# A change to a kernel

A Trainium2 kernel in raw Bass. Each change is traced through the code before it is run; then its result is given, and at the end why.

## The inputs

The reference program's inputs, by name, type and shape:

~~~text
x: float32 [6250, 256]
src: int32 [206250]
dst: int32 [206250]
edge_type_8: int32 [206250]
L0_gnn_weights: float32 [3, 8, 256, 256]
L0_gnn_roots: float32 [3, 256, 256]
L0_gnn_biases: float32 [3, 256]
L0_mix_ln1_g: float32 [256]
L0_mix_ln1_b: float32 [256]
L0_mix_Wx: float32 [256, 256]
L0_mix_bx: float32 [256]
L0_mix_Wq: float32 [32, 4]
L0_mix_Wk: float32 [32, 4]
L0_mix_Wv: float32 [32, 32]
L0_mix_Wo: float32 [256, 256]
L0_mix_bo: float32 [256]
L0_mix_ln2_g: float32 [256]
L0_mix_ln2_b: float32 [256]
L0_mix_W1: float32 [256, 1024]
L0_mix_b1: float32 [1024]
L0_mix_W2: float32 [1024, 256]
L0_mix_b2: float32 [256]
L0_ffn_router_w: float32 [8, 256]
L0_ffn_w1: float32 [8, 256, 256]
L0_ffn_b1: float32 [8, 256]
L0_ffn_w2: float32 [8, 256, 256]
L0_ffn_b2: float32 [8, 256]
~~~

## The kernel

This version passes the check below. Parts that the changes do not touch are left out, as marked.

~~~python
import numpy as np
import concourse.bass as bass
from concourse import mybir
from concourse.alu_op_type import AluOpType as ALU
from contextlib import ExitStack
FP32 = mybir.dt.float32
I32 = mybir.dt.int32
U32 = mybir.dt.uint32
U8 = mybir.dt.uint8
ACT = mybir.ActivationFunctionType
AX = mybir.AxisListType
EPS = 1e-5
WIN = 125
WIN_A = 112
TILE = 128
TILES = 4
RING = 8
STATIC = 7
# ... lines 19 to 28 stand in the diff
    R = t["L0_gnn_weights"].shape[1]
    ROWS = R + 1
    K = D // 128
    NW = nodes // WIN
    assert nodes % WIN == 0 and NW % 2 == 0 and NW % LN1 == 0
    body_edges = TILE * TILES * RING
    BODIES = -(-edges // body_edges)
    CHUNKS = BODIES * RING
    UNITS = CHUNKS
    FILLED = -(-edges // (TILE * TILES))
    LAST_CHUNKS = FILLED - (BODIES - 1) * RING
    NT = CHUNKS * TILES
    TB = -(-NT // 128)
    full_tiles = edges // TILE
    rest = edges - full_tiles * TILE
    full_blocks = full_tiles // 128
    last_rows = full_tiles - full_blocks * 128
    H, DH = 8, 32
    KR = t["L0_mix_Wq"].shape[1]
    HK = H * KR
    FF = t["L0_mix_W1"].shape[1]
    FJ = FF // 128
    E = t["L0_ffn_w1"].shape[0]
    PADDED = 1 << 20
    GROUP = TURNS * RING
# ... lines 54 to 61 stand in the diff
    ROW_BYTES = 4 * D
    assert nodes * R * ROW_BYTES < 1 << 31 and ROW_BYTES & (ROW_BYTES - 1) == 0
    QK = 4 * KR
    BDW = 2 * QK + 128
    table = [nc.dram_tensor(f"table{l}", [nodes * R, D], FP32).ap() for l in range(3)]
    table_nodes = [a.rearrange("(n r) d -> n (r d)", r=R) for a in table]
# ... lines 68 to 74 stand in the diff
            return ctx.enter_context(nc.sbuf_tensor(name, shape, dt))
        def sem(name):
            return ctx.enter_context(nc.semaphore(name))
        ident = sb("ident", [128, 128])
        iota_win = sb("iota_win", [128, 2 * WIN])
        win_base = sb("win_base", [128, NW])
        neg_half = sb("neg_half", [WIN, 1])
        zero_col = sb("zero_col", [128, 1])
        act_warm = sb("act_warm", [128, 1])
        ones_row = sb("ones_row", [HK, WIN])
        head_mask = sb("head_mask", [HK, D])
        iota_e = sb("iota_e", [WIN, E])
        gather_idx = sb("gather_idx", [128, TB * 128], I32)
# ... lines 88 to 94 stand in the diff
        bias_bc = sb("bias_bc", [WIN, 3, D])
        y_stage = [sb(f"y_stage{i}", [WIN, ROWS * D]) for i in range(2)]
        x_in = [sb(f"x_in{i}", [WIN, D]) for i in range(2)]
        xn_rows = [sb(f"xn_in{i}", [128, D]) for i in range(2)]
        xn_in = [a[0:WIN, :] for a in xn_rows]
        base_in = [sb(f"base_in{i}", [WIN, D]) for i in range(2)]
        hT_rows = [sb(f"hT{i}", [128, K, 128]) for i in range(2)]
        hT = [a[:, :, 0:WIN] for a in hT_rows]
        h_sum = sb("h_sum", [WIN, D])
        xhat = sb("xhat", [WIN, D])
        xhatT = sb("xhatT", [128, K, WIN])
        xnT = sb("xnT", [128, K, WIN])
        x_bufs = [*x_in, *base_in]
        stats = sb("stats", [WIN, 6])
        mv = sb("mv", [WIN, 2])
        stats0 = sb("stats0", [WIN, 6])
        mv0 = [sb(f"mv0_{i}", [WIN, 2]) for i in range(2)]
        rstd = [sb(f"rstd{i}", [WIN, 1]) for i in range(2)]
        ln1_mv = sb("ln1_mv", [WIN, NW, 2])
        ln1_scale = sb("ln1_scale", [WIN, NW])
        ln1_shift = sb("ln1_shift", [WIN, NW])
        Wx = sb("Wx", [128, K, D])
        Wo = sb("Wo", [128, K, D])
        Wqkv = sb("Wqkv", [128, BDW])
        NV = 5 * K + FJ + 2 * E * K
        vectors = sb("vectors", [128, NV])
        cols = vectors[:, 0:5 * K].rearrange("p (i k) -> p i k", k=K)
        b1_col = vectors[:, 5 * K:5 * K + FJ]
        b1e = vectors[:, 5 * K + FJ:5 * K + FJ + E * K].rearrange("p (e k) -> p e k", k=K)
        rwT = vectors[:, 5 * K + FJ + E * K:NV].rearrange("p (e k) -> p k e", k=K)
        mix_bc = sb("mix_bc", [WIN, 2, D])
        qk_all = sb("qk_all", [WIN, NW * K, 2 * QK])
        kexp = sb("kexp", [WIN, NW, HK])
        vector_rows = kexp.rearrange("p w j -> p (w j)")[0:NV, 0:128]
        VW = D + 1
        big_cols = max(NW * VW, 4 * E * D + K * FF + FJ * D)
        big = sb("big", [128, big_cols])
        v_all = big[0:WIN, 0:NW * VW].rearrange("p (w d) -> p w d", d=VW)
        w1e = big[:, 0:K * E * D].rearrange("p (e k d) -> p e k d", e=E, k=K)
        w2e = big[:, K * E * D:2 * K * E * D].rearrange("p (e k d) -> p e k d", e=E, k=K)
        moe_cols = 2 * K * E * D
        W1 = big[:, moe_cols:moe_cols + K * FF].rearrange("p (k f) -> p k f", k=K)
        W2 = big[:, moe_cols + K * FF:moe_cols + K * FF + FJ * D].rearrange("p (j d) -> p j d", j=FJ)
        b2e = sb("b2e", [E, D])
        kmax_part = sb("kmax_part", [WIN, HK])
        kmax = sb("kmax", [HK, 1])
        kdiag = sb("kdiag", [HK, HK])
        kv_recip = sb("kv_recip", [HK, 1])
        kvT = sb("kvT", [128, K, HK])
        kvWo = sb("kvWo", [HK, D])
        q_cur = sb("q_cur", [WIN, HK])
        qT = sb("qT", [HK, WIN])
        fx = sb("fx", [WIN, D])
        r0 = [sb(f"r0_{i}", [WIN, D]) for i in range(2)]
        gT = sb("gT", [128, FJ, WIN])
        GB = FJ // K
        gT_flat = gT.rearrange("p j n -> p (j n)")
        xmT = gT[:, 0:K, :]
        root0 = gT_flat[:, K * WIN:K * WIN + K * D].rearrange("p (k d) -> p k d", k=K)
        qk_max = gT[0:WIN, :, :].rearrange("p j n -> p (j n)")[:, 0:NW * K * 4].rearrange("p (n h) -> p n h", h=4)
        qk_sum = qk_max
        kv_scaled = fx[0:HK, :]
        kv = r0[0][0:HK, :]
        res_win = sb("res_win", [WIN, D])
        small = sb("small", [WIN, 16])
        newton = sb("newton", [WIN, 5])
        top8 = sb("top8", [WIN, 8])
        top8_idx = sb("top8_idx", [WIN, 8], U32)
        top_idx = sb("top_idx", [WIN, 2])
        probs = sb("probs", [WIN, E])
        pick = sb("pick", [WIN, 2, E])
        combine = sb("combine", [WIN, E])
        combT = sb("combT", [E, WIN])
        acc = r0
        NB_INTS = NW + 3
        LAST, MORE, PASSES, FREES = 0, NW, 2 * NW, 2 * NW + 1
        bounds = sb("bounds", [1, 2 * NW + 2], I32)
        bounds_f = sb("bounds_f", [NW, 8])
        bounds_row = qk_all[0:1, :, :].rearrange("p a b -> p (a b)")[:, 0:7 * NB_INTS].rearrange("p (i n) -> p i n", i=7)
        PREP = TB * 128
        prep_i = big[:, 0:PREP].bitcast(I32)
        prep_f = big[:, PREP:2 * PREP]
        prep_d = big[:, 2 * PREP:3 * PREP].bitcast(I32)
        prep_df = big[:, 3 * PREP:4 * PREP]
        prep_t = big[:, 4 * PREP:5 * PREP].bitcast(I32)
# ... lines 180 to 182 left out
        assert 3 * ordC <= RING * TILES * D
        order_a = ring[:, 0:ordC].bitcast(I32)
        order_b = ring[:, ordC:2 * ordC].bitcast(I32)
# ... lines 186 to 238 left out
        gathered = [[sem(f"gathered{s}_{h}") for h in range(TILES // HALF)] for s in range(RING)]
        halves_ready = sem("halves_ready")
        rows_whole = sem("rows_whole")
        rows_kept = sem("rows_kept")
        rows_read = sem("rows_read")
# ... lines 244 to 308 left out
        def read_int(eng, at, top):
            ap = bounds[0:1, bass.ds(at, 1)] if not isinstance(at, int) else bounds[0:1, at:at + 1]
            return eng.value_load(ap, min_val=0, max_val=top)
        PREP_AT, ROWS_AT = 10, 11
        BOUNDS_AT = ROWS_AT + TB + 2
        LAST_TOP = (UNITS - 1) * NW
        MORE_TOP = 3 * NW * UNITS + 1
        def window(w):
            return (w, w % 2, w // 2)
        def products_before(phase, w):
            return w * 4 if phase == 0 else 4 * NW + ((phase - 1) * NW + w) * 5
        def dve_blocks_before(phase, w):
            return w if phase == 0 else NW + ((phase - 1) * NW + w) * 2
        def windows(eng, body, tail):
            last = None
            for w in range(NW):
                cur = window(w)
                body(cur, last)
                last = cur
            tail(last)
        ORDERS = [(1, 0, 2, 3)] + [(1, 0, 4, 2, 3)] * 2
        BANK = [(ps_y[0], ps_y[1], ps_b, ps_c)] + [(ps_y[0], ps_y[1], ps_y[0], ps_y[1], ps_y[1])] * 2
        @block.sync
        def _(sp):
            for i in range(1, 4):
                sp.dma_start(x_bufs[i][:, :], t["x"][i * WIN:(i + 1) * WIN, :]).then_inc(x0_loaded[i], 16)
            sp.wait_ge(x0_loaded[3], 16)
            for b in range(4):
                sp.wait_ge(W0_loaded[b], 16 * K)
            def behind_block(w):
                sp.wait_ge(y_done, 4 * (w + 1))
            sp.wait_ge(prep_zeroed, 1)
            for i, (name, dst) in enumerate((("src", prep_i), ("edge_type_8", prep_t), ("dst", prep_d))):
                behind_block(1 + i)
                a = t[name]
                v = dst[:, 0:TB * 128].rearrange("p (b f) -> p b f", f=128)
                if full_blocks:
                    sp.dma_start(v[:, 0:full_blocks, :], a[0:full_blocks * 128 * TILE]
                                 .rearrange("(b p f) -> p b f", p=128, f=TILE)).then_inc(edges_loaded, 16)
                sp.dma_start(v[0:last_rows, full_blocks, :],
                             a[full_blocks * 128 * TILE:full_tiles * TILE]
                             .rearrange("(p f) -> p f", f=TILE)).then_inc(edges_loaded, 16)
                sp.dma_start(v[last_rows:last_rows + 1, full_blocks, 0:rest],
                             a[full_tiles * TILE:edges].rearrange("(p f) -> p f", p=1)).then_inc(edges_loaded, 16)
            a = t["dst"]
            behind_block(4)
            whole_a = a.rearrange("(p f) -> p f", p=SP_)
            for p0, p1 in spread_rows(SP_):
                sp.dma_start(order_a[p0:p1, :], whole_a[p0:p1, :]).then_inc(edges_loaded, 16)
            behind_block(5)
            whole_b = a[1:1 + (SP_ - 1) * ordC].rearrange("(p f) -> p f", p=SP_ - 1)
            for p0, p1 in spread_rows(SP_ - 1):
                sp.dma_start(order_b[p0:p1, :], whole_b[p0:p1, :]).then_inc(edges_loaded, 16)
            sp.dma_start(order_b[SP_ - 1:SP_, 0:ordC - 1], a[1 + (SP_ - 1) * ordC:edges]
                         .rearrange("(p f) -> p f", p=1)).then_inc(edges_loaded, 16)
            sp.wait_ge(consts_made, 5)
            n_mix = 0
            def mix(dst, src):
                nonlocal n_mix
                n_mix += 1
                if n_mix % 2:
                    behind_block(5 + n_mix // 2)
                sp.dma_start(dst, src).then_inc(mix_loaded, 16)
            mix(root0, t["L0_gnn_roots"][0].rearrange("(k p) e -> p k e", p=128))
            mix(Wx[:, :, :], t["L0_mix_Wx"].rearrange("(k p) e -> p k e", p=128))
            mix(Wo[:, :, :], t["L0_mix_Wo"].rearrange("(k p) e -> p k e", p=128))
            for i, name in enumerate(("ln1_g", "ln1_b", "bx", "ln2_g", "ln2_b")):
                mix(vector_rows[i * K:(i + 1) * K, :], t["L0_mix_" + name].rearrange("(k p) -> k p", p=128))
            at = 5 * K + FJ
            mix(vector_rows[5 * K:at, :], t["L0_mix_b1"].rearrange("(j p) -> j p", p=128))
            mix(vector_rows[at:at + E * K, :], t["L0_ffn_b1"].rearrange("e (k p) -> (e k) p", p=128))
            mix(vector_rows[at + E * K:NV, :], t["L0_ffn_router_w"].rearrange("e (k p) -> (e k) p", p=128))
            mix(mix_bc[:, 0, :], t["L0_mix_bo"].unsqueeze(0).broadcast_to([WIN, D]))
            mix(mix_bc[:, 1, :], t["L0_mix_b2"].unsqueeze(0).broadcast_to([WIN, D]))
            for j in range(4):
                mix(Wqkv[j * DH:(j + 1) * DH, j * KR:(j + 1) * KR], t["L0_mix_Wq"])
                mix(Wqkv[j * DH:(j + 1) * DH, QK + j * KR:QK + (j + 1) * KR], t["L0_mix_Wk"])
                mix(Wqkv[j * DH:(j + 1) * DH, 2 * QK + j * DH:2 * QK + (j + 1) * DH], t["L0_mix_Wv"])
            mix(b2e[:, :], t["L0_ffn_b2"])
            assert n_mix == N_MIX
            for l in range(3):
                behind_block(24 + 2 * l)
# ... lines 391 to 414 stand in the diff
                sp.wait_ge(slots_free, chunk + 1)
                c = (OWN % RING + 1) * TILES
                sp.dma_start(ring[:, (c - OWN_TILES) * D:c * D], own_tiles[:, :]).then_inc(own_landed, 16)
            for l in range(3):
                for i in range(2):
                    sp.wait_ge(table_stored[i], stored_before(l + 1, 0, i))
                with sp.Fori(0, passes) as p:
                    round_ = sp.snap(passes * l + p)
                    before = [sp.snap(round_ * (of_slot * 16 * HALF) + 16 * HALF) for of_slot in (BODIES, BODIES - 1)]
# ... lines 424 to 433 stand in the diff
                            own = turn == TURNS - 1
                            fewer = [sp.snap(group * (TURNS * 16 * HALF - 16 * n) + b + (turn * 16 * HALF - 16 * n * own))
                                     for n, b in zip(OWN_IN_HALF, before_fewer)]
                            for s in range(RING):
                                for h in range(TILES // HALF):
                                    if s == OWN % RING and OWN_IN_HALF[h]:
                                        sp.wait_ge(gathered[s][h], fewer[h])
                                        if own:
                                            sp.wait_ge(own_landed, done)
# ... lines 443 to 453 stand in the diff
                                sp.wait_ge(gathered[s][h], sp.snap(before[0] + (BODIES - 1) * 16 * HALF))
                            sp.sem_inc(halves_ready, 1)
        @block.gpsimd
        def _(pool):
            lo = full_blocks * 128
            nc.gpsimd.memset(prep_i[:, lo:TB * 128], 0)
            nc.gpsimd.memset(prep_t[:, lo:TB * 128], 0)
            nc.gpsimd.memset(order_b[:, ordC - 1:ordC], PADDED)
            nc.gpsimd.memset(prep_d[:, lo:TB * 128], PADDED).then_inc(prep_zeroed, 1)
            nc.gpsimd.memset(ident[:], 1.0).then_inc(consts_made, 1)
            pool.wait_ge(consts_made, 1)
            nc.gpsimd.affine_select(out=ident[:], in_=ident[:], compare_op=ALU.is_equal, fill=0.0,
                                    base=0, pattern=[[-1, 128]], channel_multiplier=1).then_inc(consts_made, 1)
            nc.gpsimd.iota(iota_win[:, :], pattern=[[1, 2 * WIN]], base=0, channel_multiplier=0,
                           allow_small_or_imprecise_dtypes=True)
            nc.gpsimd.iota(win_base[:, :], pattern=[[WIN, NW]], base=0, channel_multiplier=0,
                           allow_small_or_imprecise_dtypes=True)
            nc.gpsimd.iota(iota_e[:, :], pattern=[[1, E]], base=0, channel_multiplier=0,
                           allow_small_or_imprecise_dtypes=True)
            nc.gpsimd.iota(thresholds[:, :], pattern=[[0, 1]], base=WIN, channel_multiplier=WIN,
                           allow_small_or_imprecise_dtypes=True)
            nc.gpsimd.memset(neg_half[:], -0.5)
            for i in range(2):
                nc.gpsimd.memset(xn_rows[i][:, :], 0.0)
            nc.gpsimd.memset(zero_col[:], 0.0)
            nc.gpsimd.memset(ones_row[:], 1.0)
            nc.gpsimd.memset(ones_col[:], 1.0)
            nc.gpsimd.memset(Wqkv[:], 0.0)
            nc.gpsimd.memset(head_mask[:], 1.0).then_inc(consts_made, 1)
            pool.wait_ge(consts_made, 3)
            mask = head_mask[:, :].rearrange("p (h d) -> p h d", h=H)
            nc.gpsimd.affine_select(out=mask, in_=mask, compare_op=ALU.is_ge, fill=0.0,
                                    base=0, pattern=[[-KR, H], [0, DH]], channel_multiplier=1).then_inc(consts_made, 1)
            pool.wait_ge(consts_made, 4)
            nc.gpsimd.affine_select(out=mask, in_=mask, compare_op=ALU.is_ge, fill=0.0,
                                    base=KR - 1, pattern=[[KR, H], [0, DH]], channel_multiplier=-1).then_inc(consts_made, 1)
            def ln1_scales(turn):
                c0, c1 = (turn - 1) * LN1, turn * LN1
                pool.wait_ge(ln1_vars, turn)
                nc.gpsimd.tensor_tensor(ln1_scale[:, c0:c1], ln1_mv[:, c0:c1, 1],
                                        neg_half[:, :].broadcast_to([WIN, LN1]), ALU.pow).then_inc(ln1_scaled, 1)
            pool.wait_ge(consts_made, 5)
            for w in range(NW):
                pool.wait_ge(var_ready, w + 1)
                nc.gpsimd.tensor_tensor(rstd[w % 2][:, :], mv0[w % 2][:, 1:2], neg_half[:, :],
                                        ALU.pow).then_inc(rstd_ready, 1)
                if w > LN1 and w % LN1 == 1:
                    ln1_scales(w // LN1)
            ln1_scales(NW // LN1)
            pool.wait_ge(bounds_done, 1)
            passes = read_int(pool, PASSES, NW)
            pool.wait_ge(prep_ev, 2 * TB + 1)
            for l in range(3):
                for i in range(2):
                    pool.wait_ge(table_stored[i], stored_before(l + 1, 0, i))
                with pool.Fori(0, passes) as p:
                    before = pool.snap((passes * l + p) * CHUNKS)
                    for chunk in range(CHUNKS):
                        s = chunk % RING
                        if chunk >= CHUNKS - RING + LAST_CHUNKS:
                            continue
                        pool.wait_ge(slots_free, before + (chunk + 1))
                        apart(pool)
                        for j in range(TILES):
                            if chunk < GROUPS * GROUP and chunk % GROUP == OWN and j >= TILES - OWN_TILES:
                                continue
                            c = s * TILES + j
                            tile = chunk * TILES + j
                            n = min(TILE, edges - tile * TILE)
                            assert n > 0
                            nc.gpsimd.indirect_dma_start(
                                ring[0:n, c * D:(c + 1) * D], None, table[l],
                                bass.IndirectOffsetOnAxis(ap=gather_idx[0:n, tile:tile + 1].bitcast(U32), axis=0)
                                ).then_inc(gathered[s][j // HALF], 16)
        @block.scalar
        def _(act):
            def evac_y(phase, win, blocks):
                w, parity, turn = win
                T = w + phase * NW
                if 0 in blocks and not (phase == 0 and isinstance(w, int) and w < 2):
# ... lines 534 to 538 left out
            def store_y(phase, win):
# ... lines 540 to 543 left out
                for p0, p1 in ((0, WIN_A), (WIN_A, WIN)):
                    act.dma_start(table_nodes[phase][bass.ds(w * WIN + p0, p1 - p0), :],
# ... lines 546 to 576 left out
            def rows(a, w):
                return a[bass.ds(w * WIN, WIN), :]
# ... lines 579 to 619 left out
            def phase1(cur, prev):
# ... lines 621 to 626 left out
                nc.scalar.activation(xhat[:, :], xn_in[parity][:, :], ACT.Identity,
                                     scale=ln1_scale[:, bass.ds(w, 1)],
                                     bias=ln1_shift[:, bass.ds(w, 1)]).then_inc(xhat_ready, 1)
# ... lines 630 to 645 left out
            def projections(w):
# ... lines 647 to 652 left out
                nc.scalar.copy(v_all[:, bass.ds(w, 1), 0:D].rearrange("p w (c d) -> p (w c) d", c=K),
# ... lines 654 to 676 left out
            def copy_q(w):
                nc.scalar.copy(q_cur[:, :].rearrange("p (c j) -> p c j", c=K),
                               qk_all[:, bass.ds(w * K, K), 0:QK]).then_inc(q_ready, 1)
# ... lines 680 to 794 left out
        def _(dve):
# ... lines 796 to 806 left out
            def rsqrt(chain, done, var):
# ... lines 808 to 811 left out
                chain(nc.vector.tensor_scalar(bits.bitcast(I32), v.bitcast(I32), 1, None,
                                              ALU.logical_shift_right), done)
                chain(nc.vector.tensor_scalar(y.bitcast(I32), bits.bitcast(I32), -1.0, float(0x5F3759DF),
# ... lines 815 to 859 left out
            def unit_tables():
# ... lines 861 to 866 left out
                for at, values, whole in ((LAST, last_units, all_last), (MORE, more_of, all_more)):
                    once(nc.vector.tensor_scalar(values, values, regular, None, ALU.mult))
                    nc.vector.scalar_tensor_tensor(out=bounds[0:1, at:at + NW], in0=whole, scalar=general,
# ... lines 870 to 937 left out
            frees_left = dve.snap(read_int(dve, FREES, NW))
            def whole_number(reg, top):
                return dve.snap(reg, min_val=0, max_val=top)
            def onehots(out, n, nodes, col, count):
                return nc.vector.tensor_tensor(
                    out, targets[:, bass.ds(col, count)].unsqueeze(2).broadcast_to([128, count, n]),
# ... lines 944 to 947 left out
            def unit(l, w, i):
                if i == STATIC - 1:
                    more_units(l, w)
                k = (l * NW + w) * STATIC + i
                if i == STATIC - 1:
                    pos = dve.snap(read_int(dve, LAST + w, LAST_TOP))
                    dve.reg_mov(start, pos)
                else:
                    pos = dve.snap(whole_number(start, LAST_TOP) + i)
                col = dve.snap((pos % UNITS) * TILES)
                if k >= STATIC:
                    dve.wait_ge(onehot_used, k - (STATIC - 1))
                if i == FIRST or (i == 0 and w == 0):
                    dve.wait_ge(nodes_moved, l * NW + w + 1)
                ahead = i < FIRST and w > 0
                onehots(onehot[i][:, :, :], WIN, nodes_next[(w - 1) % 2] if ahead else nodes_now[w % 2], col,
                        TILES).then_inc(onehot_ready, 1)
            def more_units(l, w):
                first = dve.snap(whole_number(start, LAST_TOP) + (STATIC - 1))
                with dve.Fori(first, dve.snap(first + read_int(dve, MORE + w, UNITS))) as pos:
                    n = whole_number(done, MORE_TOP)
                    col = dve.snap((pos % UNITS) * TILES)
                    for h in range(2):
                        dve.wait_ge(more_used[h], n)
                        apart(dve)
                        onehots(onehot_more[h][:, :, :], WIN, nodes_now[w % 2],
                                dve.snap(col + h * HALF), HALF).then_inc(more_ready[h], 1)
                    dve.reg_mov(done, dve.snap(n + 1))
            def summing(l, w):
                if l:
                    dve.wait_ge(base_loaded[w % 2], 16 * ((l - 1) * (NW // 2) + w // 2 + 1))
                dve.wait_ge(onehot_used, (l * NW + w + 1) * STATIC)
                if 1 <= l * NW + w <= 2 * NW:
                    dve.wait_ge(tr_done, l * NW + w)
                nc.vector.tensor_tensor(h_sum[:, :], ps_out[w % 2][0:WIN, 0:D],
                                        base_in[w % 2][:, :] if l else bias_bc[:, 0, :], ALU.add).then_inc(summed, 1)
            def layer_begun(l):
                dve.reg_mov(start, 0)
                set_nodes(0)
                for i in range(FIRST):
                    unit(l, 0, i)
            def layer(l, body, tail):
                def units(w):
                    def step(*which):
                        for i in which:
                            unit(l, w, i)
                            if i == STATIC - 1 and w + 1 < NW:
                                first_units(w + 1)
                    return step
                def first_units(w):
                    for i in range(FIRST):
                        unit(l, w, i)
                if l != 1:
                    layer_begun(l)
                for w in range(NW):
                    prev = window(w - 1) if w else None
                    if prev:
                        summing(l, w - 1)
                        set_nodes(w)
                    body(window(w), prev, units(w))
                summing(l, NW - 1)
                tail(window(NW - 1))
            def free_rest():
                with dve.Fori(0, frees_left) as _:
                    dve.sem_inc(slots_free, 1)
            def phase1(cur, prev, step):
                w = cur[0]
                step(3, 4, 5)
                if prev:
                    evac_y(1, prev, 1)
                step(6)
                if prev:
                    evac_y(1, prev, 4)
                if w < NW - 1:
                    take_qk(w)
            def take_qk(w):
                dve.wait_ge(qkv_done, w + 1)
                dve.wait_ge(v_copied, w + 1)
                nc.vector.tensor_copy(qk_all[:, w * K:(w + 1) * K, :],
                                      ps_c[0:WIN, 0:K * BDW].rearrange("p (c d) -> p c d", c=K)[:, :, 0:2 * QK]
                                      ).then_inc(qk_copied, 1)
            def phase1_tail(win):
                evac_y(1, win)
# ... lines 1031 to 1037 stand in the diff
            dve.wait_ge(v_copied, NW)
            q4 = qk_all[:, :, 0:QK].rearrange("p n (h r) -> p n h r", r=KR)
            qmax_b = qk_max[:, :, :].unsqueeze(3).broadcast_to([WIN, NW * K, 4, KR])
            once(nc.vector.tensor_reduce(qk_max[:, :, :], q4, axis=AX.X, op=ALU.max))
            nc.vector.tensor_tensor(q4, q4, qmax_b, ALU.subtract).then_inc(mid_dve, 1)
            k_by_col = qk_all[:, :, QK:2 * QK].rearrange("p (w c) j -> p c j w", c=K)
            nc.vector.tensor_reduce(kmax_part[:, :].rearrange("p (c j) -> p c j", c=K), k_by_col,
                                    axis=AX.X, op=ALU.max).then_inc(mid_ops, 1)
            dve.wait_ge(mid_pe, 1)
            once(nc.vector.tensor_reduce(kmax[:, :], ps_a[0:HK, 0:WIN], axis=AX.X, op=ALU.max))
            nc.vector.tensor_scalar(kdiag[:, :], ident[0:HK, 0:HK], kmax[:, :], None, ALU.mult).then_inc(mid_ops, 1)
            dve.wait_ge(mid_pe, 2)
            kb = ps_b[0:WIN, 0:HK].rearrange("p (c j) -> p c j", c=K)
            for c in range(K):
                last = nc.vector.tensor_tensor(
                    kexp[:, :, c * QK:(c + 1) * QK],
                    qk_all[:, :, QK:2 * QK].rearrange("p (w c) j -> p w c j", c=K)[:, :, c, :],
                    kb[:, c, :].unsqueeze(1).broadcast_to([WIN, NW, QK]), ALU.subtract)
            last.then_inc(mid_dve, 1)
            dve.wait_ge(mid_act, 1)
            once(nc.vector.tensor_reduce(qk_sum[:, :, :], q4, axis=AX.X, op=ALU.add))
            once(nc.vector.reciprocal(qk_sum[:, :, :], qk_sum[:, :, :]))
            nc.vector.tensor_tensor(q4, q4, qk_sum[:, :, :].unsqueeze(3).broadcast_to([WIN, NW * K, 4, KR]),
                                    ALU.mult).then_inc(mid_dve, 1)
            dve.wait_ge(mid_pe, 3)
            once(nc.vector.reciprocal(kv_recip[:, :], ps_c[0:HK, D:VW]))
            once(nc.vector.tensor_scalar(kv_scaled[:, :], ps_c[0:HK, 0:D], kv_recip[:, :], None, ALU.mult))
            nc.vector.tensor_tensor(kv[:, :], kv_scaled[:, :], head_mask[:, :], ALU.mult).then_inc(mid_ops, 1)
            dve.wait_ge(mid_pe, 4)
            nc.vector.tensor_copy(kvT[:, :, :], ps_a[:, 0:K * HK].rearrange("p (k j) -> p k j", k=K)).then_inc(mid_ops, 1)
            dve.wait_ge(mid_pe, 5)
            nc.vector.tensor_copy(kvWo[:, :], ps_b[0:HK, 0:D]).then_inc(mid_ops, 1)
            def phase2(cur, prev, step):
                w, parity, turn = cur
                step(3, 4, 5)
                if prev:
                    evac_y(2, prev, 1)
                step(6)
                if prev:
                    evac_y(2, prev, 4)
                if w < NW - 1:
                    attended(cur)
                if prev and w < NW - 1:
                    residual(prev)
            def attended(cur):
                w, parity, turn = cur
                done = w * P2_CHAIN + NW * S_CHAIN
                chain = Chain(dve_chain, dve)
                dve.wait_ge(xn_loaded[parity], turn * 16 + (16 + 16 * (NW // 2)))
                dve.wait_ge(x_loaded[parity], turn * 16 + 16)
                chain(nc.vector.tensor_tensor(fx[:, :], xn_in[parity][:, :], mix_bc[:, 0, :], ALU.add), done)
                dve.wait_ge(attn_done, w + 1)
                chain(nc.vector.tensor_tensor(fx[:, :], ps_a[0:WIN, 0:D], fx[:, :], ALU.add), done)
                chain(nc.vector.bn_stats(stats[:, :], fx[:, :]), done)
                apart(dve)
                chain(nc.vector.bn_aggr(mv[:, :], stats[:, :]), done)
                rsqrt(chain, done, mv[:, 1:2])
                nc.vector.tensor_scalar(xhat[:, :], fx[:, :], mv[:, 0:1], newton[:, 2:3],
                                        ALU.subtract, ALU.mult).then_inc(xhat_ready, 1)
                chain(nc.vector.scalar_tensor_tensor(out=r0[parity][:, :], in0=fx[:, :], scalar=0.5,
                                                     in1=x_in[parity][:, :], op0=ALU.add, op1=ALU.add), done)
                chain(nc.vector.tensor_tensor(r0[parity][:, :], r0[parity][:, :], mix_bc[:, 1, :], ALU.add), done)
                assert chain.n == P2_CHAIN, chain.n
            def residual(win):
                w, parity, _ = win
                if not (isinstance(w, int) and w == 0):
                    dve.wait_ge(res_stored, w * 16)
                dve.wait_ge(ffo_done, w + 1)
                nc.vector.tensor_tensor(res_win[:, :], ps_tr[0:WIN, D:2 * D], r0[parity][:, :], ALU.add).then_inc(res_ready, 1)
            def phase2_tail(win):
                evac_y(2, win)
                free_rest()
                attended(win)
                residual(window(win[0] - 1))
                residual(win)
            layer(1, phase2, phase2_tail)
            def layer_out(cur):
                w, parity, turn = cur
                done = w * P3_CHAIN + NW * (S_CHAIN + P2_CHAIN)
                chain = Chain(dve_chain, dve)
# ... lines 1118 to 1201 left out
        def _(pe):
# ... lines 1203 to 1218 left out
            def firsts_to_blocks():
                pe.wait_ge(prep_ev, 2 * TB)
                firsts = targets[0:1, 0:NT].rearrange("p (c j) -> p c j", j=TILES)[:, :, 0]
# ... lines 1222 to 1275 left out
            passes = pe.snap(read_int(pe, PASSES, NW))
            landed = None
            def whole_number(reg, top):
                return pe.snap(reg, min_val=0, max_val=top)
            def add_tile(w, lhsT, slot, j, first=False, last=False):
                return nc.tensor.matmul(ps_out[w % 2][0:WIN, 0:D], lhsT,
                                        ring[:, bass.ds(slot + j * D, D)], start=first, stop=last)
            def unit(l, w, i):
# ... lines 1284 to 1287 left out
                pos = pe.snap(whole_number(start, LAST_TOP) + (0 if last else i))
                slot = pe.snap((pos % RING) * (TILES * D))
# ... lines 1290 to 1292 left out
                for j in range(TILES):
                    if j % HALF == 0:
                        pe.wait_ge(halves_ready, pos * (TILES // HALF) + landed + j // HALF)
                    mm = add_tile(w, onehot[i][:, j, :], slot, j, i == 0 and j == 0, last and j == TILES - 1)
# ... lines 1297 to 1299 left out
            def more_units(l, w):
                first = pe.snap(whole_number(start, LAST_TOP) + (STATIC - 1))
                with pe.Fori(first, pe.snap(first + read_int(pe, MORE + w, UNITS))) as pos:
                    n = whole_number(done, MORE_TOP)
                    slot = pe.snap((pos % RING) * (TILES * D))
                    for h in range(2):
                        pe.wait_ge(halves_ready, pos * (TILES // HALF) + landed + h)
# ... lines 1307 to 1312 left out
                    pe.reg_mov(done, pe.snap(n + 1))
            def layer_begun(l):
                nonlocal landed
                landed = pe.snap(passes * (l * CHUNKS * (TILES // HALF)) + 1)
# ... lines 1317 to 1574 left out
def kernel(**inputs):
# ... lines 1576 to 1579 left out
    for name, value in inputs.items():
        a = np.ascontiguousarray(value)
        arrays[f"in_{name}_dram"] = a
        t[name] = nc.dram_tensor(f"in_{name}_dram", a.shape, mybir.dt.from_np(a.dtype), kind="ExternalInput").ap()
    t["out"] = nc.dram_tensor(_OUT, arrays["in_x_dram"].shape, FP32, kind="ExternalOutput").ap()
# ... lines 1585 to 1587 left out
~~~

## The check

Each version is built for the chip and then run in the instruction-level simulator with its race detector on. The run must end, and the outputs must be finite and agree with the reference within bounds. A version can fail by a data race, a semaphore race, a deadlock, NaN or inf, wrong values, a read of memory that it has not written, or a refusal by the build. The simulator fills memory that was never written with NaN and refuses most reads of bytes that still belong to an earlier tile.

## Change 1, to the kernel above

~~~diff
--- before.py
+++ after.py
@@ -19,10 +19,12 @@
 FIRST = 3
 HALF = 2
 LN1 = 5
-TURNS = 2
-OWN_TILES = 1
-ROWS_A_HALF = 5
+TURNS = 5
+OWN_TILES = 3
+FETCHES = 70
+COPY_AHEAD = 6
 ROWS_A_LOAD = 16
+ROWS_A_LINE = 32
 def gps_program(nc, t):
     nodes, D = t["x"].shape
     edges = t["src"].shape[0]
@@ -54,8 +56,7 @@
     GROUPS = (BODIES - 1) // TURNS
     OWN = GROUP - 1
     OWN_ROWS = OWN_TILES * TILE
-    FETCHES = -(-OWN_ROWS // ROWS_A_HALF)
-    COPY_AT = 2 * GROUP - 4
+    COPY_AT = 2 * GROUP - COPY_AHEAD
     assert FETCHES <= COPY_AT - 1 and 1 <= OWN_TILES <= TILES and TURNS > 1
     assert GROUPS * TURNS == BODIES - 1
     OWN_IN_HALF = [max(0, min(HALF, OWN_TILES - TILES + (h + 1) * HALF)) for h in range(TILES // HALF)]
@@ -68,7 +69,7 @@
     base_dram = [nc.dram_tensor(f"base{l}", [nodes, D], FP32).ap() for l in (1, 2)]
     xn_dram = nc.dram_tensor("xn_scratch", [nodes, D], FP32).ap()
     res_dram = nc.dram_tensor("res_scratch", [nodes, D], FP32).ap()
-    own_rows = nc.dram_tensor("own_rows", [GROUPS, OWN_ROWS], I32).ap()
+    own_rows = nc.dram_tensor("own_rows", [GROUPS + 1, OWN_ROWS], I32).ap()
     with ExitStack() as ctx:
         ctx.enter_context(nc.allow_non_contiguous_dma(reason="a few vectors go to a feature a partition"))
         def sb(name, shape, dt=FP32):
@@ -88,7 +89,7 @@
         targets = sb("targets", [128, TB * 128])
         ring = sb("ring", [128, RING * TILES * D])
         own_tiles = sb("own_tiles", [TILE, OWN_TILES * D])
-        rows_now = sb("rows_now", [1, OWN_ROWS], I32)
+        rows_now = sb("rows_now", [OWN_ROWS // ROWS_A_LINE, ROWS_A_LINE], I32)
         onehot = [sb(f"onehot{i}", [128, TILES, WIN]) for i in range(STATIC)]
         onehot_more = [sb(f"onehot_more{i}", [128, HALF, WIN]) for i in range(2)]
         W = sb("W", [128, K, ROWS * D])
@@ -391,24 +392,30 @@
                 sp.dma_start(bias_bc[:, l, :], t["L0_gnn_biases"][l:l + 1, :].broadcast_to([WIN, D])
                               ).then_inc(gnn_bias_loaded, 16)
             sp.wait_ge(rows_whole, 1)
-            for g in range(GROUPS):
-                tile = (g * GROUP + OWN + 1) * TILES - OWN_TILES
+            for g in range(GROUPS + 1):
+                tile = (g % GROUPS * GROUP + OWN + 1) * TILES - OWN_TILES
                 b, p = tile // 128, tile % 128
                 sp.dma_start(own_rows[g:g + 1, :].rearrange("o (j r) -> (o j) r", j=OWN_TILES),
                              prep_t[p:p + OWN_TILES, b * 128:(b + 1) * 128]).then_inc(rows_kept, 16)
-            sp.wait_ge(rows_kept, 16 * GROUPS)
+            sp.wait_ge(rows_kept, 16 * (GROUPS + 1))
             sp.wait_ge(bounds_done, 1)
             passes = read_int(sp, PASSES, NW)
             at_byte = [sp.alloc_register(f"at_byte{i}") for i in range(ROWS_A_LOAD)]
             table_bytes = [a.rearrange("(o n) d -> o (n d)", o=1).bitcast(U8) for a in table]
             def fetch_row(l, r):
-                if r % ROWS_A_LOAD == 0:
-                    sp.load(at_byte, rows_now[0:1, r:r + ROWS_A_LOAD])
+                j, p = r // TILE, r % TILE
+                line, at = r // ROWS_A_LINE, r % ROWS_A_LINE
+                if at % ROWS_A_LOAD == 0:
+                    sp.load(at_byte, rows_now[line:line + 1, at:at + ROWS_A_LOAD])
                 byte = bass.RuntimeValue.of_register_unchecked(at_byte[r % ROWS_A_LOAD]
                                                                ).with_bounds(min_val=0, max_val=(nodes * R - 1) * ROW_BYTES)
-                j, p = r // TILE, r % TILE
                 sp.dma_start(own_tiles[p:p + 1, j * D:(j + 1) * D].bitcast(U8),
                              table_bytes[l][:, bass.ds(byte, ROW_BYTES)]).then_inc(rows_landed, 16)
+            def rows_before(at):
+                return min(at, FETCHES) * OWN_ROWS // FETCHES
+            def read_rows(group):
+                sp.dma_start(rows_now[:, :], own_rows[bass.ds(group, 1), :].rearrange("o (j r) -> (o j) r", r=ROWS_A_LINE)
+                             ).then_inc(rows_read, 16)
             def own_to_ring(chunk):
                 sp.wait_ge(rows_landed, 16 * OWN_ROWS)
                 sp.sem_clear(rows_landed)
@@ -424,10 +431,10 @@
                     chunks = sp.snap(round_ * CHUNKS)
                     before_fewer = [sp.snap(round_ * ((BODIES - 1) * 16 * HALF - 16 * own * GROUPS) + 16 * HALF)
                                     for own in OWN_IN_HALF]
+                    read_rows(0)
                     with sp.Fori(0, GROUPS) as group:
-                        sp.dma_start(rows_now[:, :], own_rows[bass.ds(group, 1), :]).then_inc(rows_read, 16)
+                        sp.wait_ge(rows_read, sp.snap((round_ * (GROUPS + 1) + group) * 16 + 16))
                         done = sp.snap((round_ * GROUPS + group) * 16 + 16)
-                        sp.wait_ge(rows_read, done)
                         at = 0
                         for turn in range(TURNS):
                             landed = [sp.snap(group * (TURNS * 16 * HALF) + n + turn * (16 * HALF)) for n in before]
@@ -443,11 +450,13 @@
                                     else:
                                         sp.wait_ge(gathered[s][h], landed[s >= LAST_CHUNKS])
                                     sp.sem_inc(halves_ready, 1)
-                                    for r in range(at * ROWS_A_HALF, min((at + 1) * ROWS_A_HALF, OWN_ROWS)):
+                                    for r in range(rows_before(at), rows_before(at + 1)):
                                         fetch_row(l, r)
                                     at += 1
                                     if at == COPY_AT:
                                         own_to_ring(sp.snap(group * GROUP + chunks + OWN))
+                                    if at == FETCHES:
+                                        read_rows(sp.snap(group + 1))
                     for s in range(RING):
                         for h in range(TILES // HALF):
                             if s < LAST_CHUNKS:
@@ -1031,7 +1040,7 @@
                 free_rest()
                 layer_begun(1)
                 take_qk(win[0])
-            dve.wait_ge(rows_kept, 16 * GROUPS)
+            dve.wait_ge(rows_kept, 16 * (GROUPS + 1))
             nc.vector.memset(v_all[:, :, D:VW], 1.0)
             layer(0, phase1, phase1_tail)
             dve.wait_ge(qk_copied, NW)
~~~

### Trace

1. The hunks in order:
- Constants: `TURNS` 2 to 5, `OWN_TILES` 1 to 3, `FETCHES` 70, `COPY_AHEAD` 6, `ROWS_A_LINE` 32; `GROUP` and the tile counts follow.
- `COPY_AT = 2 * GROUP - COPY_AHEAD`; the derived `FETCHES` goes.
- `own_rows` gets `GROUPS + 1` rows of `OWN_ROWS`.
- `rows_now` becomes `[OWN_ROWS // 32, 32]`; `own_tiles` grows through `OWN_TILES`.
- The `rows_kept` fill runs `GROUPS + 1` times, SP's wait follows; `fetch_row` loads by line; `rows_before` and `read_rows` are new.
- `read_rows(0)` precedes the group loop; the `rows_read` wait has a new value.
- Fetches are spread by `rows_before`; the next read is issued at `at == FETCHES`.
- DVE waits for `16 * (GROUPS + 1)` on `rows_kept`.

2. Constants. `GROUP` = 5·8 = 40, `OWN` = 39, `OWN_ROWS` = 384, `COPY_AT` = 74. `FETCHES <= COPY_AT - 1` is 70 <= 73. `GROUPS * TURNS == BODIES - 1` needs BODIES-1 divisible by 5; this is left open. `OWN_IN_HALF`: half 0 is min(2, 3-4+2) = 1; half 1 is min(2, 3) = 2.

3. Space. `own_tiles` gains 2·D·4 bytes per partition, 2 KiB if D is 256; `rows_now` falls from 512 bytes to 128. The total cannot be formed, since several allocations are not printed.

4. Row table fill. The tile is (g·40+40)·4-3 = 160g+157. Modulo 32 this is always 29, so the slice covers rows 29 to 31 of some 32-row part: for g=0 b=1, p=29; for g=3 p=125, ending at 128. It never leaves its block. The extra row g=GROUPS repeats group 0's tiles, so the dynamic row `group + 1` = GROUPS is both in bounds and written. `sp.wait_ge(rows_kept, 16 * (GROUPS + 1))` precedes every read.
Does DVE overwrite `prep_t` (part of `big`) with the `v_all` memset too early? Its printed wait has the same new total, so the extra read of `prep_t` is covered there.

5. Shape of the line read. `own_rows[ds(group,1), :]` rearranged with r=32 is [12, 32], equal to `rows_now`. For r=0: j=0, p=0, line 0, at 0, a load of 16. For r=16: line 0, at 16. For r=32: line 1, at 0. For r=383: j=2, p=127, line 11, at 31, register 15, filled at r=368. Each register index `r % 16` equals the position in its load, and r ascends without gaps. Loads use one partition of `rows_now` and 16 integers, all inside the row.

6. Fetch spread. `rows_before(0)`=0, `rows_before(1)`=5, `rows_before(35)`=192, `rows_before(70)`=384; beyond 70 the range is empty. The count is exactly 384, so `sp.wait_ge(rows_landed, 16 * OWN_ROWS)` = 6144 can be met. All increments are in before the clear, and the next fetch is issued by the same engine after the clear. The Trainium skill does not say that a semaphore tops out below 6144.

7. Copy point against deadlock. At `at`=74 SP has signalled turn 4, s=4, half 1. It then waits for `slots_free` of chunk 39, whose slot was last held by chunk 31. Both halves of chunk 31 were signalled at counts 63 and 64. PE can therefore consume chunk 31 without anything SP still holds back. The copy is issued before the `own_landed` waits at counts 79 and 80. No cycle appears in the printed lines.

8. Gather counts for slot 7, taking round 0 and group 0. After four ordinary turns each half has 4·2·16 = 128. Own turn, half 0: 32+128-16 = 144, one tile gathered. Half 1: 32+128-32 = 128, since Pool skips j=1,2,3 and half 1 has no gather. Then `own_landed >= 16` supplies the missing data. Group 1, turn 0, half 1: 160-32+32 = 160 = 128+32. These agree with Pool's skip `j >= TILES - OWN_TILES`.

9. `own_tiles` reuse. The copy reads it; `own_landed` is waited at the own turn, before the group ends and before the next group's first fetch. Ring writes: Pool writes tile 0 of slot 7, the copy columns 29·D to 32·D. They are disjoint, and both writers wait for the same slot count.

10. `rows_read` counts, with G groups. Round 0: read 0 gives 16; group 0 waits for 16; read 1 is issued at count 70 and gives 32; group 1 waits for 32. The last group issues read G, giving 16(G+1). Round 1 issues read 0, giving 16(G+2), and waits for (G+1)·16+16, the same. Each wait is the full sum of all issued reads, so partial counts of two reads cannot meet it early.

11. Reuse of `rows_now` inside a group. Does read g+1 overwrite lines still being loaded? The last load is at r=368, before count 70, and the following fetches on SP already use its registers. The read is issued after `fetch_row` of r=383 on the same sequencer. The rows arrive in registers, so nothing later in the group touches `rows_now`.

12. Reuse across rounds is the risky place. Read G is issued in the last group at count 70; no `rows_read` wait follows before the next round's `read_rows(0)` writes the same 12 lines. Are the two writes unordered? A shared queue alone gives no order of writes. Between them, however, SP issues `own_to_ring` at count 74 and waits for its `own_landed` at count 79. That copy is 128 partitions on both sides, so it runs on all 16 SDMA engines; read G, with 12 rows, uses a subset. The Trainium skill's DMA page says that each engine's semaphore increment is a strongly ordered write, landing only after every earlier write from that engine. The full 16 of `own_landed` therefore implies that read G has landed. The order is indirect: a detector that credits only a DMA's own semaphore would report two unordered writes here. Both writes carry identical bytes, so values are unaffected.

13. Weighing. Counts, shapes and bounds close. Open are the divisibility of BODIES-1 by 5, the space total and how the detector treats step 12. The riskiest new access is `read_rows(0)` over the unawaited last read; the line that closes it is `sp.wait_ge(own_landed, done)`. The forecast is a pass, with a data race on `rows_now` as the first alternative.

Verdict before the run: it passes the check (chance of passing: 60 in 100).

### Result

The version failed with a semaphore race.

~~~text
SemaphoreRace: The program ends on core 0 but no engine of the core is ordered after these semaphore increments. Wait for each on core 0 before the program ends (a plain Pool drain also waits for Pool's own DMAs):
  semaphore $167 rows_read: SP (I-2208) (incremented it to 528)
~~~

## Trying a fix

The message says that `rows_read`, raised to 528 by SP, has increments that nothing is ordered after when the program ends. Each round issues `read_rows(0)` and, at `at == FETCHES`, `read_rows(sp.snap(group + 1))` in every group: GROUPS + 1 reads. The waits at the group starts count only GROUPS of them in the last round. The 528 is 33 reads, likely three rounds of 11, and the last wait is then for 512. The change's prefetch in the last group sets this off; step 12 saw that read unawaited only between rounds, where the next round's wait counts it. A repair can wait for the full total. Placed after the group loop in each round, the wait also orders read GROUPS before the next `read_rows(0)` overwrites `rows_now`.

~~~diff
--- before.py
+++ after.py
@@ -458,4 +458,5 @@
                                     if at == FETCHES:
                                         read_rows(sp.snap(group + 1))
+                    sp.wait_ge(rows_read, sp.snap((round_ * (GROUPS + 1) + GROUPS) * 16 + 16))
                     for s in range(RING):
                         for h in range(TILES // HALF):
~~~

After a round SP has issued (round + 1) · (GROUPS + 1) reads, and the new wait asks for exactly 16 times that, 528 at the end. The reads depend on no other engine, so the wait cannot close a cycle. It adds one computed register value and no space. The remaining risk is a second fault, in the values, that this report hid; the counts in the trace speak against one. Chance of passing: 86 in 100.

The patched version passed the check.

The run confirms that every `rows_read` increment is now waited for; the patched version was not run on a chip. The patch cures the fault, and the prefetch within a round stays. SP now takes up the rest of the round and the next `read_rows(0)` only once the final read has landed. Skipping that read in a round's last group, with the waits counting `GROUPS` reads a round, would be another place to mend; that version was not run.

## Why change 1 failed

The deciding rule comes from the message: some engine must be ordered after every DMA's semaphore increment before the program ends. Before the change, each read was followed at once by `sp.wait_ge(rows_read, done)`, so no increment was left over.

On a chip no harm follows: the Trainium skill's DMA page makes a semaphore increment land after every earlier write of its SDMA engine. SP's later 128-partition copy uses all 16, and SP waits for its `own_landed`.

The trace in hindsight. Step 12 saw that "no `rows_read` wait follows before the next round's `read_rows(0)`", but asked only about two writes to `rows_now` between rounds. The final round, where no next round exists, was never visited. Step 10 wrote "Each wait is the full sum of all issued reads"; that is true of each wait, but it does not show that each increment is followed by a wait. Step 13's "Counts, shapes and bounds close" is therefore false for `rows_read`.

Step 13 then named a data race on `rows_now` as the alternative. The message names none; the patched version orders those writes explicitly. Step 12's engine argument stands for the chip, but it does not answer the checker's rule about the program's end. The divisibility that step 2 left open is settled by the build, which got past `assert GROUPS * TURNS == BODIES - 1`.

To carry over. When a DMA is turned into a prefetch one trip ahead, count its issues against its waits through the last trip of the last round. Some engine must be ordered after the final read's semaphore increment before the program ends, as by a wait for the full count, even if the data is never used.
